# A change to a kernel

A Trainium2 kernel in raw Bass. Each change is traced through the code before it is run; then its result is given, and at the end why.

## The inputs

From the reference program:

~~~python
kernel_name = 'mk_decoder_preln_d1_seqx_r4_d077a1'
~~~

The reference program's inputs, by name, type and shape:

~~~text
x: float32 [8, 512, 512]
ctx_2048: float32 [8, 64, 512]
mask_BxS2_bk0: bool [8, 64]
L0_attn_slope_rate: float32 [16, 1, 1]
L0_attn_w_qkv: float32 [6144, 512]
L0_attn_w_gate: float32 [2048, 512]
L0_attn_w_out: float32 [512, 2048]
L0_attn_norm_w: float32 [2048]
L0_ffn_w_gate: float32 [1408, 512]
L0_ffn_w_up: float32 [1408, 512]
L0_ffn_w_down: float32 [512, 1408]
L0_ffn_up_reorder_index: int32 [512]
L0_ffn_down_reorder_index: int32 [1408]
~~~

## The kernel

This version passes the check below. Parts that the changes do not touch are left out, as marked.

~~~python
from contextlib import ExitStack
import numpy as np
import concourse.bass as bass
from concourse import mybir
P = 128
ALU = mybir.AluOpType
ACT = mybir.ActivationFunctionType
AX = mybir.AxisListType.X
F32 = mybir.dt.float32
F32R = mybir.dt.float32r
F16 = mybir.dt.float16
BF16 = mybir.dt.bfloat16
# ... lines 13 to 22 left out
    def __init__(self, sem, base=0):
        self.sem, self.base, self.n = sem, base, 0
# ... lines 25 to 28 left out
    def wait(self, eng, back=0):
# ... lines 30 to 54 left out
def layer(nc, x, ctx, ctx_t, pad_mask, slope, w_qkv1, w_qkv2, w_gate, w_out, norm_w, f_gate, f_up, f_down,
          up_idx, down_idx, out):
    B, S, D = x.shape
# ... lines 58 to 60 left out
    with ExitStack() as top:
        c = Shared()
        c.ident = top.enter_context(nc.sbuf_tensor("ident", [P, P], F32))
# ... lines 64 to 66 left out
        c.bank = [top.enter_context(nc.psum_tensor(f"bank{i}", [P, 512], F32)) for i in range(8)]
        constants(nc, c, slope, decay_dram)
        attention(nc, c, x, w_qkv1, w_qkv2, w_gate, w_out, norm_w, decay_dram, x1_dram)
        F = f_gate.shape[0]
# ... lines 71 to 74 left out
        c.up_sc = top.enter_context(nc.sbuf_tensor("up_sc", [P, F], F32))
# ... lines 76 to 83 left out
def scope(nc, stage):
    c = ExitStack()
    return (c, lambda name, shape, dt=F32: c.enter_context(nc.sbuf_tensor(f"{stage}_{name}", shape, dt)),
            lambda name: c.enter_context(nc.semaphore(f"{stage}_{name}")))
def prime(nc, semaphores):
    with nc.Block() as block:
        @block.sync
        def _(sp):
            for s in semaphores:
                sp.sem_inc(s, 1)
def constants(nc, c, slope, decay_dram):
    NH, _, S = decay_dram.shape
    ctx, sb, sem = scope(nc, "constants")
    with ctx:
# ... lines 98 to 109 left out
        with nc.Block() as block:
# ... lines 111 to 131 left out
            def _(act):
                act.wait_ge(s_dv, 4)
                for h in range(NH):
                    if h >= 2:
                        act.wait_ge(s_dec, h - 1)
                    nc.scalar.activation(dec_e[:, h % 2, :], dist[:, :], ACT.Exp,
                                         scale=slope_b[:, h:h + 1]).then_inc(s_exp, 1)
# ... lines 139 to 152 left out
def ffn_weights(nc, c, f_gate, f_up, f_down, up_idx, down_idx):
    F, D = f_gate.shape
    KD, KF = D // P, F // P
    FS = spans(F)
    ident, bank = c.ident, c.bank
# ... lines 158 to 160 left out
    ctx, sb, sem = scope(nc, "ffn_weights")
    with ctx:
# ... lines 163 to 184 left out
        with nc.Block() as block:
            @block.gpsimd
            def _(g):
# ... lines 188 to 201 left out
                for n, (kind, t) in enumerate(tasks):
# ... lines 203 to 216 left out
            def _(act):
                def scaled(n):
# ... lines 219 to 222 left out
                    nc.scalar.activation(v32[:, s, 0:w], w_v[:, s, 0:w], ACT.Copy,
                                         scale=w_s[:, s, 2:3]).then_inc(s_v, 1)
                    nc.scalar.activation(v_small[:, s, 0:w], w_v[:, s, 0:w], ACT.Copy,
                                         scale=w_s[:, s, 3:4]).then_inc(s_vs, 1)
                scaled(0)
                for n, (kind, t) in enumerate(tasks):
# ... lines 229 to 233 left out
                    for k in range(nb):
                        ins = nc.scalar.activation(
                            dst[:, k, t * P:(t + 1) * P],
                            bank[2 * (n % 2) + k // 8][:, (k % 8) * 64:(k % 8 + 1) * 64].bitcast(BF16),
                            ACT.Copy, scale=cnt_col[:, first + k:first + k + 1])
                    ins.then_inc(s_evac, 1)
            @block.tensor
            def _(pe):
                pe.wait_ge(s_pool, 2)
                for n in range(KD):
                    pe.wait_ge(s_hot, n + 1)
                    pe.matmul(bank[3][:, 0:D], ones16[:, :], hot[:, n % 2, 0:D], start=(n == 0),
                              stop=(n == KD - 1)).then_inc(s_cnt, 1)
                for n in range(KF):
                    pe.wait_ge(s_hot, KD + n + 1)
                    for i, (a, w) in enumerate(FS):
                        mm = pe.matmul(bank[4 + i][:, 0:w], ones16[:, :], hot[:, (KD + n) % 2, a:a + w],
                                       start=(n == 0), stop=(n == KF - 1))
                    mm.then_inc(s_cnt, 1)
                for n in range(KD + KF):
                    pe.wait_ge(s_dv, 3 + 2 * (1 + len(FS)))
# ... lines 255 to 257 left out
                    pe.transpose(bank[n % 2][:, 0:P], src, ident[:, :]).then_inc(s_turn, 1)
                for n, (kind, t) in enumerate(tasks):
# ... lines 260 to 263 left out
                    for k in range(KF if kind == "d" else KD):
                        mm = pe.transpose(bank[2 * (n % 2) + k // 8][:, (k % 8) * 64:(k % 8 + 1) * 64].bitcast(BF16),
# ... lines 266 to 270 left out
                    pe.matmul(bank[6 + n % 2][:, 0:P], c.ones[:, :], diag[:, n % 2, :], start=True,
                              stop=True).then_inc(s_spread, 1)
            @block.vector
            def _(v):
# ... lines 275 to 288 left out
                def spread(n):
                    kind, t = tasks[n]
                    v.wait_ge(s_spread, n + 1)
                    dst = {"g": c.gate_sc, "u": c.up_sc, "d": c.down_sc}[kind][:, t * P:(t + 1) * P]
                    if kind == "u":
                        v.tensor_tensor(dst, bank[6 + n % 2][:, 0:P], down_named[:, t * P:(t + 1) * P],
                                        ALU.mult).then_inc(s_scale, 1)
                    else:
                        v.tensor_copy(dst, bank[6 + n % 2][:, 0:P]).then_inc(s_scale, 1)
# ... lines 298 to 310 left out
                for named, cnt, parts in ((c.up_named, up_cnt, [(3, 0, D)]),
                                          (down_named, down_cnt, [(4 + i, a, w) for i, (a, w) in enumerate(FS)])):
                    for b, a, w in parts:
                        st.did(v.tensor_scalar(named[:, a:a + w], bank[b][:, 0:w], 1.0, None, ALU.min))
                        st.did(v.tensor_scalar(cnt[:, a:a + w], bank[b][:, 0:w], -(2.0 ** 18), None, ALU.mult))
                for n in range(KD + KF):
                    v.wait_ge(s_turn, n + 1)
                    v.tensor_copy(cnt_col[:, n:n + 1], bank[n % 2][:, 0:1]).then_inc(s_col, 1)
# ... lines 319 to 337 left out
def attention(nc, c, x, w_qkv1, w_qkv2, w_gate, w_out, norm_w, decay_dram, x1_dram):
    B, S, D = x.shape
    NH = decay_dram.shape[0]
    KD, KT, NP = D // P, S // P, NH // 2
    assert KD == 4 and KT == 4
    ident, bank = c.ident, c.bank
    ctx, sb, sem = scope(nc, "attention")
    with ctx:
# ... lines 346 to 351 left out
        raw = [sb(f"raw{i}", [P, n]) for i, n in enumerate(WN)]
        wh = [sb(f"w_hi{i}", [P, n], F32R) for i, n in enumerate(WN)]
        wl = [sb(f"w_lo{i}", [P, n], F32R) for i, n in enumerate(WN)]
# ... lines 355 to 369 left out
        W, Y = bank[0:4], bank[4:8]
# ... lines 371 to 379 left out
        s_q, s_k, s_v = sem("q_summed"), sem("k_summed"), sem("v_summed")
        s_s, s_g, s_o, s_op = sem("scores_summed"), sem("gate_summed"), sem("o_summed"), sem("y_added")
# ... lines 382 to 390 left out
        s_ssum, s_fin, s_sread = sem("squares_summed"), sem("batch_end_steps"), sem("sum_of_squares_read")
        s_x1, s_x1out = sem("x1_ready"), sem("x1_stored")
        LN_STEPS, FIN_STEPS = 2 * KT + 2 + 13, 13
        prime(nc, [s_normed, *s_wh, *s_wl, *s_mask, s_x1, s_ssum, s_op, s_acc, s_qm, s_km, s_vm, s_o, s_og, s_sq,
                   s_gate, s_ogl, s_x1out, s_xt, s_ln, s_sread])
        PASSES = [(0, 0), (0, 1), (1, 0)]
        with nc.Block() as block:
# ... lines 398 to 451 left out
            def _(act):
# ... lines 453 to 470 left out
                def slot(pair, j, last, after=None):
                    n = pair * 2 + j
                    for i, (a, e) in enumerate(((0, 512), (512, 896), (896, 1408))):
# ... lines 474 to 476 left out
                    sig(gate[:, :], W[3][:, :], s_g, n, s_og, s_gate)
# ... lines 478 to 480 left out
                    if not last:
                        sig(sig_q[:, :], W[0][:, :], s_q, n + 1, s_qm, s_sigq)
                    if j == 1:
                        act.wait_ge(s_g, n + 1)
# ... lines 485 to 488 left out
                    if last:
                        x_hi(after)
                    if not last:
# ... lines 492 to 505 left out
                def batch(b, first):
                    sig(sig_q[:, :], W[0][:, :], s_q, b * NH, s_qm, s_sigq)
# ... lines 508 to 523 left out
            def _(pe):
                def head_rows(dst, i, col):
                    for k in range(KD):
                        for n, (a, b) in enumerate(PASSES):
# ... lines 528 to 533 left out
                def values(pair):
                    for t in range(KT):
                        for k in range(KD):
                            for n, (a, b) in enumerate(PASSES):
# ... lines 538 to 551 left out
                def slot(pair, j, last, after=None):
# ... lines 553 to 557 left out
                    for t in range(KT):
# ... lines 559 to 563 left out
                        for i, (a, b) in enumerate(PASSES):
# ... lines 565 to 569 left out
                    head_rows(W[3][:, :], 2, j * P).then_inc(s_g, 1)
                    if not last:
                        wait_part(1 if j == 0 else 0, pair + j)
                        pe.wait_ge(s_mask[j], pair * 3 + 1 + 1)
                        head_rows(W[0][:, :], 1 if j == 0 else 0, 0).then_inc(s_q, 1)
# ... lines 575 to 578 left out
                    for t in range(KT):
                        for i, (a, b) in enumerate(PASSES):
# ... lines 581 to 585 left out
                    if not last:
# ... lines 587 to 596 left out
                    for t in range(KT):
                        for i, (a, b) in enumerate(PASSES):
# ... lines 599 to 602 left out
                with pe.Fori(0, B) as b:
# ... lines 604 to 606 left out
                    head_rows(W[0][:, :], 0, 0).then_inc(s_q, 1)
# ... lines 608 to 626 left out
            def _(v):
# ... lines 628 to 675 left out
                def slot(pair, j, last, after=None):
# ... lines 677 to 687 left out
                    for i, (a, e) in enumerate(((0, 512), (512, 896), (896, 1408))):
                        v.wait_ge(s_sh, n * 3 + i + 1)
                        v.tensor_tensor(sl[:, a:e], sf[:, a:e], sh[:, a:e].bitcast(F32), ALU.subtract).then_inc(s_sl, 1)
                    if not last:
# ... lines 692 to 703 left out
                    if not last:
                        if j == 1:
                            values(pair + 1)
                        keys(n + 1)
                    else:
                        x_lo(after)
                v.memset(sf[:, OFF[3]:OFF[3] + P], 0.0).then_inc(s_fin, 1)
                v.wait_ge(s_nw, 16)
                norm_scales(0)
                norm(0)
                x_lo(0)
                with v.Fori(0, B) as b:
                    queries(b * NH)
                    keys(b * NH, W[1])
                    values(b * NP)
                    with v.Fori(0, NP - 1) as p:
                        nw_of = lambda pair, j: nw[:, bass.ds(p * 2 + j, 1)]
                        for j in range(2):
                            slot(b * NP + p, j, False)
                    nw_of = lambda pair, j: nw[:, NH - 2 + j:NH - 1 + j]
                    slot(b * NP + (NP - 1), 0, False)
                    norm_scales(b + 1)
                    slot(b * NP + (NP - 1), 1, True, b + 1)
                    st = Steps(s_fin, b * FIN_STEPS + 1)
                    v.wait_ge(s_ssum, b + 1 + 1)
                    v.tensor_copy(sm[:, 4, :], W[1][:, :].rearrange("p (t c) -> p t c", c=P)[:, :, 0]
                                  ).then_inc(s_sread, 1)
                    v.wait_ge(s_sread, b + 1 + 1)
                    rsqrt(v, st, sm[:, 5, :], sm[:, 4, :], sm[:, 6, :], sm[:, 7, :], float(NH * P), RMS_EPS)
                    st.wait(v)
                    assert st.n == FIN_STEPS
                    v.wait_ge(s_op, b * NH + NH + 1)
                    v.wait_ge(s_xres, b * 16 + 16)
                    v.wait_ge(s_x1out, b * 16 + 1)
                    for t in range(KT):
                        v.scalar_tensor_tensor(out=x1[:, t, :], in0=Y[t][:, :], scalar=sm[:, 5, t:t + 1],
                                               in1=x_res[:, t, :], op0=ALU.mult, op1=ALU.add).then_inc(s_x1, 1)
def tail(nc, c, ctx_rows, ctx_t, pad_mask, x1_dram, out):
    B, S, D = x1_dram.shape
    M = ctx_rows.shape[1]
    F = c.gate_sc.shape[1]
    KD, KT, KF = D // P, S // P, F // P
    T = B * KT
    FS = spans(F)
    out_tiles = out.rearrange("b (t p) d -> (b t) p d", p=P)
    NF = len(FS)
    assert NF % 2 == 1 and KT % 4 == 0 and KT == 4
    bank, ident = c.bank, c.ident
    ctx, sb, sem = scope(nc, "tail")
    with ctx:
        x1, x2 = sb("x1", [P, KT, D]), sb("x2", [P, KT, D])
        h, hT = sb("h", [P, D]), sb("hT", [P, KD, P])
        mem, memT = sb("mem", [P, B, D]), sb("memT", [P, B, KD, P])
        mk8 = sb("mk8", [P, B * M // 4], I32)
        mk, mneg, any_mk = sb("mk", [P, B * M]), sb("mneg", [P, B * M]), sb("any_mk", [P, B])
        stats, mv = sb("stats", [P, 2, 6]), sb("mv", [P, 2, 2])
        nr, rs, nb = sb("newton", [P, 4, 2]), sb("rstd", [P, 2]), sb("neg_mean_rstd", [P, 2])
        rx, sy = sb("rx", [P, 12]), sb("sy", [P, 2])
        kf = sb("kf", [P, 4, 2])
        sx, st_ = sb("sx", [P, 2]), sb("st", [P, 2])
        sc, pr, pT = sb("sc", [P, M]), sb("pr", [P, P]), sb("pT", [P, P])
        sxm = sb("softmax", [P, 8])
        xm, xv, xs = sb("xm", [P, D]), sb("xv", [P, D]), sb("xs", [P, D])
        xmag, xsum = sb("xmag", [P, D], U32), sb("xsum", [P, D])
        q16, qT = sb("q16", [P, D], BF16), sb("qT", [P, KD, P], BF16)
        g_, u_, sg, t_ = sb("g", [P, F]), sb("u", [P, F]), sb("sig", [P, F]), sb("t", [P, F])
        tv, ts_ = sb("tv", [P, F]), sb("ts", [P, F])
        tmag, tsum = sb("tmag", [P, F], U32), sb("tsum", [P, F])
        t16, tT = sb("t16", [P, F], BF16), sb("tT", [P, KF, P], BF16)
        yo = sb("yo", [P, 2, D])
        x3 = sb("x3", [P, 2, D])
        s_memT, s_mem, s_mask, s_pad, s_k = sem("memT_landed"), sem("mem_landed"), sem("mask_landed"), sem("pads_cleared"), sem("constants_ready")
        s_masks = sem("masks_ready")
        s_ld = [sem(f"x1_{t}_landed") for t in range(KT)]
        s_out = [sem(f"out{i}_stored") for i in range(2)]
        s_ln2, s_h, s_hs = sem("norm2_steps"), sem("h_ready"), sem("h_scale_ready")
        s_rstd, s_rs, s_sx, s_nb = sem("rstd_steps"), sem("rstd_ready"), sem("gate_up_scale_ready"), sem("bias_steps")
        s_hT, s_hTc, s_sc = sem("h_turned"), sem("h_turned_copied"), sem("scores_summed")
        s_soft, s_max, s_exp = sem("softmax_steps"), sem("max_ready"), sem("exp_ready")
        s_pT, s_pTc, s_rd = sem("p_turned"), sem("p_turned_copied"), sem("readout_summed")
        s_den, s_x2 = sem("denominator_steps"), sem("x2_ready")
        s_ln3, s_xr = sem("norm3_steps"), sem("x_scale_ready")
# ... lines 786 to 798 stand in the diff
        def batches(eng, step):
            for t in range(KT):
                step(t, t, 0, True, False)
            with eng.Fori(1, B - 1) as b:
                for t in range(KT):
                    step(b * KT + t, t, b, False, False)
            for t in range(KT):
                step((B - 1) * KT + t, t, B - 1, False, True)
        with nc.Block() as block:
            @block.sync
            def _(sp):
                def load(t, b):
                    sp.dma_start(x1[:, t, :], x1_dram[b, t * P:(t + 1) * P, :]).then_inc(s_ld[t], 16)
                def step(n, t, b, first, last):
                    if not last or t + 3 < KT:
                        sp.wait_ge(s_x2, n + 1)
                        load((t + 3) % KT, b + (t + 3) // KT)
                    if not first or t > 1:
                        store(n - 2, t)
                def store(n, t):
                    sp.wait_ge(s_fin, n + 2)
                    sp.dma_start(out_tiles[n], x3[:, t % 2, :]).then_inc(s_out[t % 2], 16)
                sp.dma_start(mk8[:, :], pad_mask.rearrange("b m -> () (b m)").to_broadcast([P, B * M // 4])
                             ).then_inc(s_mask, 16)
                for t in range(3):
                    load(t, 0)
                sp.wait_ge(s_pad, 3)
                for b in range(B):
                    sp.dma_start(memT[:, b, :, 0:M], ctx_t[b].rearrange("(k p) m -> p k m", p=P)).then_inc(s_memT, 16)
                sp.dma_start(mem[0:M, :, :], ctx_rows.rearrange("b m d -> m b d")).then_inc(s_mem, 16)
                batches(sp, step)
                store(T - 2, KT - 2)
                store(T - 1, KT - 1)
                for q in s_out:
                    sp.wait_ge(q, 16 * T // 2 + 1)
            @block.gpsimd
# ... lines 835 to 844 stand in the diff
                    g.wait_ge(s_yo, n + 2)
                    g.wait_ge(s_out[t % 2], (n - t % 2) * 8 + 1)
                    g.tensor_tensor(x3[:, t % 2, :], yo[:, t % 2, :], x2[:, t, :], ALU.add).then_inc(s_fin, 1)
                def rstd(n3, n2):
                    calls = n2 if n2 is not None else n3 + 2
                    lo, hi = 0 if n2 is not None else 1, 2 if n3 is not None else 1
                    base = calls * RSTD + 1
                    x, xh, y, a = (nr[:, k, lo:hi] for k in range(4))
                    eps, half, three, minus = (kf[:, k, lo:hi] for k in range(4))
                    if n2 is not None:
                        g.wait_ge(s_ln2, n2 * 3 + 4)
                    if n3 is not None:
                        g.wait_ge(s_ln3, n3 * 3 + 4)
                    g.wait_ge(s_rs, calls + 1)
                    def did(n, ins):
                        ins.then_inc(s_rstd, 1)
                        g.wait_ge(s_rstd, base + n + 1)
                    did(0, g.tensor_tensor(x, mv[:, lo:hi, 1], eps, ALU.add))
                    did(1, g.tensor_tensor(xh, x, half, ALU.mult))
                    did(2, g.tensor_tensor(y, x, half, ALU.pow))
                    did(3, g.tensor_tensor(a, y, y, ALU.mult))
                    did(4, g.tensor_tensor(a, a, xh, ALU.mult))
                    did(5, g.tensor_tensor(a, a, three, ALU.add))
                    if n2 is not None:
                        g.wait_ge(s_h, n2 + 1)
                    if n3 is not None:
                        g.wait_ge(s_sx, n3 + 1)
                    g.tensor_tensor(rs[:, lo:hi], y, a, ALU.mult).then_inc(s_rs, 1)
                    if n2 is not None:
                        g.wait_ge(s_rs, calls + 2)
                        g.tensor_tensor(nb[:, 1:2], mv[:, 0, 0:1], rs[:, 0:1], ALU.mult).then_inc(s_nb, 1)
                        g.wait_ge(s_nb, n2 + 2)
                        g.tensor_tensor(nb[:, 0:1], nb[:, 1:2], minus[:, 0:1], ALU.mult).then_inc(s_hs, 1)
                def step(n, t, b, first, last):
                    if not last or t + 1 < KT:
                        rstd(n + 1, n + 3 if not last or t + 3 < KT else None)
                    silu_up(n)
                    if not first or t > 1:
                        finish(n - 2, (t + 2) % KT)
                g.memset(mem[:, :, :], 0.0).then_inc(s_pad, 1)
                g.memset(memT[:, :, :, :], 0.0).then_inc(s_pad, 1)
                g.memset(pr[:, :], 0.0).then_inc(s_pad, 1)
                for k, value in enumerate((LN_EPS, -0.5, 1.5, -1.0)):
                    g.memset(kf[:, k, :], value).then_inc(s_k, 1)
                g.wait_ge(s_k, 4)
                rstd(None, 0)
                rstd(None, 1)
                rstd(0, 2)
                batches(g, step)
                finish(T - 2, KT - 2)
                finish(T - 1, KT - 1)
            @block.scalar
            def _(act):
                def exp(n):
                    act.wait_ge(s_max, n + 2)
                    act.wait_ge(s_pT, n + 1)
                    nc.scalar.activation(pr[:, 0:M], sc[:, :], ACT.Exp, bias=sxm[:, 1:2],
                                         accum_out=sxm[:, 2:3]).then_inc(s_exp, 1)
                    act.wait_ge(s_pT, n + 2)
                    act.wait_ge(s_rd, n + 1)
                    nc.scalar.copy(pT[:, :], bank[5][:, 0:P]).then_inc(s_pTc, 1)
                def x_scaled(n):
                    act.wait_ge(s_xr, 2 * n + 3)
                    act.wait_ge(s_q, n + 1)
                    nc.scalar.activation(xv[:, :], xm[:, :], ACT.Copy, scale=rx[:, 6:7]).then_inc(s_xv, 1)
                    nc.scalar.activation(xs[:, :], xm[:, :], ACT.Copy, scale=rx[:, 7:8]).then_inc(s_xs, 1)
                def normed(n, t):
                    act.wait_ge(s_hs, n + 2)
                    act.wait_ge(s_hT, n + 1)
                    nc.scalar.activation(h[:, :], x1[:, t, :], ACT.Identity, bias=nb[:, 0:1],
                                         scale=rs[:, 0:1]).then_inc(s_h, 1)
                def h_turned(n):
                    act.wait_ge(s_hT, n + 2)
                    act.wait_ge(s_sc, n + 1)
                    nc.scalar.copy(hT[:, :, :], bank[4][:, :].rearrange("p (k i) -> p k i", i=P)).then_inc(s_hTc, 1)
                def x_turned(n):
                    act.wait_ge(s_qT, n + 2)
                    act.wait_ge(s_gu, n * 2 * NF + 1)
                    nc.scalar.copy(qT[:, :, :], bank[4][:, 0:KD * P // 2].bitcast(BF16)
                                   .rearrange("p (k i) -> p k i", i=P)).then_inc(s_qTc, 1)
                def t_turned(n):
                    act.wait_ge(s_y, n + 1)
                    for i in range(2):
                        k = min(8, KF - 8 * i)
# ... lines 929 to 936 stand in the diff
                def t_scaled(n):
                    act.wait_ge(s_tscale, 2 * n + 3)
                    act.wait_ge(s_tq, n + 1)
# ... lines 940 to 952 stand in the diff
                        x_turned(n + 1)
                    if not first or t > 0:
                        t_turned(n - 1)
                    t_scaled(n)
                act.wait_ge(s_pad, 3)
                normed(0, 0)
                h_turned(0)
                exp(0)
                normed(1, 1)
                h_turned(1)
                normed(2, 2)
                x_scaled(0)
                x_turned(0)
                exp(1)
                h_turned(2)
                batches(act, step)
                t_turned(T - 1)
            @block.tensor
            def _(pe):
                def scores(n, b):
                    pe.wait_ge(s_h, n + 2)
                    for k in range(KD):
                        mm = pe.transpose(bank[4][:, k * P:(k + 1) * P], h[:, k * P:(k + 1) * P], ident[:, :])
                    mm.then_inc(s_hT, 1)
                    pe.wait_ge(s_hTc, n + 2)
                    for k in range(KD):
                        mm = pe.matmul(bank[5][:, 0:P], hT[:, k, :], of_batch(memT, b, k), start=(k == 0),
                                       stop=(k == KD - 1))
                    mm.then_inc(s_sc, 1)
                def of_batch(m, b, k):
                    return m[:, b, k, :] if isinstance(b, int) else \
                        m[:, bass.ds(b, 1), k, :].rearrange("p o m -> p (o m)")
                def readout(n, b):
                    pe.wait_ge(s_exp, n + 2)
                    pe.transpose(bank[5][:, 0:P], pr[:, :], ident[:, :]).then_inc(s_pT, 1)
                    pe.wait_ge(s_pTc, n + 2)
                    pe.wait_ge(s_x2, n + 1)
                    rhs = mem[:, b, :] if isinstance(b, int) else \
                        mem[:, bass.ds(b, 1), :].rearrange("p o m -> p (o m)")
                    pe.matmul(bank[7][:, :], pT[:, :], rhs, start=True, stop=True).then_inc(s_rd, 1)
                def turn_x(n):
                    pe.wait_ge(s_q, n + 2)
                    for k in range(KD):
                        mm = pe.transpose(bank[4][:, k * 64:(k + 1) * 64].bitcast(BF16), q16[:, k * P:(k + 1) * P],
                                          c.ident_bf[:, :])
                    mm.then_inc(s_qT, 1)
                    pe.wait_ge(s_qTc, n + 2)
                def gate_up(n, t, chunks):
                    for i in chunks:
# ... lines 1002 to 1007 stand in the diff
                                mm = pe.matmul(bank[2 * j + m][:, 0:w], qT[:, k, :], wT[:, k, a:a + w],
                                               start=(k == 0), stop=(k == KD - 1))
                            mm.then_inc(s_gu, 1)
                def down(n):
                    pe.wait_ge(s_tq, n + 2)
                    for k in range(KF):
                        if k == 8:
                            mm.then_inc(s_tT, 1)
                            pe.wait_ge(s_yo, n + 1)
                        mm = pe.transpose(bank[4 + 2 * (k // 8)][:, (k % 8) * 64:(k % 8 + 1) * 64].bitcast(BF16),
                                          t16[:, k * P:(k + 1) * P], c.ident_bf[:, :])
                    mm.then_inc(s_tT, 1)
                    pe.wait_ge(s_tTc, n * 2 + 3)
                    for k in range(KF):
                        mm = pe.matmul(bank[6][:, :], tT[:, k, :], c.downT[:, k, :], start=(k == 0), stop=(k == KF - 1))
                    mm.then_inc(s_y, 1)
                def step(n, t, b, first, last):
                    gate_up(n, t, range(2, NF))
                    if not last or t + 2 < KT:
                        readout(n + 2, b + (t + 2) // KT)
                    if not last or t + 3 < KT:
                        scores(n + 3, b + (t + 3) // KT)
                    if not last or t + 1 < KT:
                        turn_x(n + 1)
                        gate_up(n + 1, (t + 1) % KT, range(2))
                    if not first or t > 0:
                        down(n - 1)
                pe.wait_ge(s_pad, 3)
                pe.wait_ge(s_memT, 16 * B)
                pe.wait_ge(s_mem, 16)
                scores(0, 0)
                readout(0, 0)
                scores(1, 0)
                turn_x(0)
                gate_up(0, 0, range(2))
                readout(1, 0)
                scores(2, 0)
                batches(pe, step)
                down(T - 1)
            @block.vector
            def _(v):
                def wait_did(s, ins, base, n):
                    ins.then_inc(s, 1)
                    v.wait_ge(s, base + n + 1)
                def norms(n3, n2, t, b):
                    parts = [(0, n2, s_ln2, x1, t)] * (n2 is not None) + [(1, n3, s_ln3, x2, (t - 2) % KT)] * (n3 is not None)
                    if n2 is not None:
                        v.wait_ge(s_ld[t], b * 16 + 16)
                    v.wait_ge(s_rs, (n2 if n2 is not None else n3 + 2) + 1)
                    if n2 is not None:
                        v.wait_ge(s_hs, n2 + 1)
                    for i, n, s, x, slot in parts:
                        v.bn_stats(stats[:, i, :], x[:, slot, :]).then_inc(s, 1)
                    for i, n, s, x, slot in parts:
                        v.wait_ge(s, n * 3 + 2)
                        v.tensor_copy(rx[:, 8 + i:9 + i], stats[:, i, 0:1]).then_inc(s, 1)
                    for i, n, s, x, slot in parts:
                        v.bn_aggr(mv[:, i, :], stats[:, i, :]).then_inc(s, 1)
                    if n3 is not None:
                        v.wait_ge(s_ln3, n3 * 3 + 4)
                        v.wait_ge(s_xs, n3 + 1)
                        v.scalar_tensor_tensor(out=xm[:, :], in0=x2[:, (t - 2) % KT, :], scalar=mv[:, 1, 0:1],
                                               in1=c.up_named[:, :], op0=ALU.subtract, op1=ALU.mult).then_inc(s_xm, 1)
                def x_scale(n):
                    v.wait_ge(s_xm, n + 1)
                    xr = n * 2 + 1
                    wait_did(s_xrs, v.tensor_reduce(rx[:, 4:5], xm[:, :], AX, ALU.max, apply_absolute_value=True), xr, 0)
                    wait_did(s_xrs, v.reciprocal(rx[:, 5:6], rx[:, 4:5]), xr, 1)
                    v.tensor_scalar(rx[:, 6:7], rx[:, 5:6], FP8_MAX, None, ALU.mult).then_inc(s_xr, 1)
# ... lines 1077 to 1082 stand in the diff
                    base = n * 3 + 1
                    col = bass.ts(b, M)
                    v.wait_ge(s_sc, n + 2)
                    v.wait_ge(s_exp, n + 1)
                    wait_did(s_soft, v.scalar_tensor_tensor(out=sc[:, :], in0=bank[5][:, 0:M], scalar=float(D) ** -0.5,
                                                            in1=mk[:, col], op0=ALU.mult, op1=ALU.mult), base, 0)
                    wait_did(s_soft, v.tensor_tensor(sc[:, :], sc[:, :], mneg[:, col], ALU.add), base, 1)
                    wait_did(s_soft, v.tensor_reduce(sxm[:, 0:1], sc[:, :], AX, ALU.max), base, 2)
                    v.tensor_scalar(sxm[:, 1:2], sxm[:, 0:1], -1.0, None, ALU.mult).then_inc(s_max, 1)
                def denominator(n, b):
                    base = n * 2 + 1
                    v.wait_ge(s_exp, n + 2)
                    wait_did(s_den, v.reciprocal(sxm[:, 3:4], sxm[:, 2:3]), base, 0)
                    wait_did(s_den, v.tensor_tensor(sxm[:, 4:5], sxm[:, 3:4], any_mk[:, bass.ds(b, 1)], ALU.mult),
                             base, 1)
                def add_readout(n, t):
                    v.wait_ge(s_rd, n + 2)
                    v.wait_ge(s_fin, n - 4 + 2) if not (isinstance(n, int) and n < 4) else None
                    v.scalar_tensor_tensor(out=x2[:, t, :], in0=bank[7][:, :], scalar=sxm[:, 4:5], in1=x1[:, t, :],
                                           op0=ALU.mult, op1=ALU.add).then_inc(s_x2, 1)
                    v.wait_ge(s_x2, n + 2)
                def x_round(n):
                    v.wait_ge(s_xv, n + 2)
                    v.wait_ge(s_xs, n + 2)
# ... lines 1107 to 1122 stand in the diff
                    v.wait_ge(s_ts, n + 1)
                    wait_did(s_tr, v.tensor_reduce(rx[:, 9:10], t_[:, :], AX, ALU.max, apply_absolute_value=True),
                             base, 0)
                    wait_did(s_tr, v.reciprocal(rx[:, 10:11], rx[:, 9:10]), base, 1)
                    v.tensor_scalar(st_[:, 0:1], rx[:, 10:11], FP8_MAX, None, ALU.mult).then_inc(s_tscale, 1)
                    v.tensor_scalar(st_[:, 1:2], rx[:, 10:11], FP8_MAX * SMALL, None, ALU.mult).then_inc(s_tscale, 1)
                    v.tensor_scalar(sy[:, t % 2:t % 2 + 1], rx[:, 9:10], -4.0 / (SMALL * FP8_MAX), None,
                                    ALU.mult).then_inc(s_ysc, 1)
                def t_round(n):
                    v.wait_ge(s_tv, n + 2)
                    v.wait_ge(s_ts, n + 2)
                    v.wait_ge(s_tT, n * 2 + 1)
                    v.wait_ge(s_tq, n + 1)
                    round_e4m3(v, s_tround, n * 2 + 1, tv[:, :], ts_[:, :], tmag[:, :], tsum[:, :], t16[:, :], s_tq)
                def y_scaled(n, t):
                    v.wait_ge(s_y, n + 2)
                    v.wait_ge(s_ysc, n + 1)
                    if not (isinstance(n, int) and n < 2):
                        v.wait_ge(s_fin, n)
                    v.scalar_tensor_tensor(out=yo[:, t % 2, :], in0=bank[6][:, :], scalar=sy[:, t % 2:t % 2 + 1],
                                           in1=c.down_sc[:, :], op0=ALU.mult, op1=ALU.mult).then_inc(s_yo, 1)
                def step(n, t, b, first, last):
                    if not last or t + 1 < KT:
                        add_readout(n + 1, (t + 1) % KT)
                    if not last or t + 2 < KT:
# ... lines 1148 to 1156 stand in the diff
                        y_scaled(n - 2, (t + 2) % KT)
                    if not last or t + 1 < KT:
                        x_round(n + 1)
                        gate_up_scale(n + 1)
                    if not first or t > 0:
                        t_round(n - 1)
                    t_scale(n, t)
                v.wait_ge(s_mask, 16)
                v.tensor_copy(mk[:, :], mk8[:, :].bitcast(U8)).then_inc(s_masks, 1)
                v.wait_ge(s_masks, 1)
                v.tensor_scalar(mneg[:, :], mk[:, :], -1.0, NEG, ALU.add, ALU.mult).then_inc(s_masks, 1)
                v.tensor_reduce(any_mk[:, :], mk[:, :].rearrange("p (b m) -> p b m", m=M), AX, ALU.max
                                ).then_inc(s_masks, 1)
                v.wait_ge(s_masks, 3)
                norms(None, 0, 0, 0)
                softmax(0, 0)
                norms(None, 1, 1, 0)
                denominator(0, 0)
                add_readout(0, 0)
                norms(0, 2, 2, 0)
                x_scale(0)
                x_round(0)
                gate_up_scale(0)
                softmax(1, 0)
                denominator(1, 0)
                batches(v, step)
                y_scaled(T - 2, KT - 2)
                t_round(T - 1)
                y_scaled(T - 1, KT - 1)
def kernel(x, ctx_2048, mask_BxS2_bk0, L0_attn_slope_rate, L0_attn_w_qkv, L0_attn_w_gate, L0_attn_w_out,
           L0_attn_norm_w, L0_ffn_w_gate, L0_ffn_w_up, L0_ffn_w_down, L0_ffn_up_reorder_index,
           L0_ffn_down_reorder_index):
    import concourse.bacc as bacc
    from concourse.bass_utils import run_bass_kernel_spmd
    x, ctx = np.asarray(x), np.asarray(ctx_2048)
    D = x.shape[2]
    NH = np.asarray(L0_attn_slope_rate).shape[0]
    KD, NP = D // P, NH // 2
    wq = np.asarray(L0_attn_w_qkv).reshape(NP, 2, 3, P, KD, P)
    wq = wq.transpose(0, 5, 4, 1, 2, 3)
    part0 = np.stack([wq[:, :, :, 0, 0], wq[:, :, :, 0, 1], wq[:, :, :, 0, 2], wq[:, :, :, 1, 2]], axis=3)
    part1 = np.stack([wq[:, :, :, 1, 0], wq[:, :, :, 1, 1]], axis=3)
    gates = np.asarray(L0_attn_w_gate).reshape(NP, 2 * P, KD, P).transpose(0, 3, 2, 1)
    outs = np.asarray(L0_attn_w_out).reshape(D, NP, 2, P).transpose(1, 3, 2, 0)
    arrays = {
        "x": x,
        "ctx": ctx,
        "ctx_t": ctx.transpose(0, 2, 1),
        "pad_mask": np.ascontiguousarray(mask_BxS2_bk0).view(np.int32),
        "slope": np.asarray(L0_attn_slope_rate).reshape(1, NH),
        "w_part0": part0.reshape(NP, P, -1),
        "w_part1": part1.reshape(NP, P, -1),
        "w_gates": gates.reshape(NP, P, -1),
        "w_outs": outs.reshape(NP, P, -1),
        "norm_w": np.asarray(L0_attn_norm_w).reshape(NH, P).T,
        "f_gate": np.asarray(L0_ffn_w_gate),
        "f_up": np.asarray(L0_ffn_w_up),
        "f_down": np.asarray(L0_ffn_w_down),
        "up_idx": np.asarray(L0_ffn_up_reorder_index).reshape(-1, P).T,
        "down_idx": np.asarray(L0_ffn_down_reorder_index).reshape(-1, P).T,
    }
    arrays = {f"in_{k}": np.ascontiguousarray(a) for k, a in arrays.items()}
    nc = bacc.Bacc("TRN2", target_bir_lowering=False, num_devices=1)
    args = [nc.dram_tensor(k, a.shape, mybir.dt.from_np(a.dtype), kind="ExternalInput").ap()
            for k, a in arrays.items()]
    out = nc.dram_tensor("out", x.shape, F32, kind="ExternalOutput").ap()
    layer(nc, *args, out)
    r = run_bass_kernel_spmd(nc, [arrays], core_ids=[0])
    return r.results[0]["out"]
~~~

## The check

Each version is built for the chip and then run in the instruction-level simulator with its race detector on. The run must end, and the outputs must be finite and agree with the reference within bounds. A version can fail by a data race, a semaphore race, a deadlock, NaN or inf, wrong values, a read of memory that it has not written, or a refusal by the build. The simulator fills memory that was never written with NaN and refuses most reads of bytes that still belong to an earlier tile. The race detector takes semaphore waits and drains, with what follows from them, as order. Queue order serves between TensorE's matmuls and transposes, except in the row-tile case below; on another engine it does not order a compute instruction's write after an earlier compute instruction's read, whatever the distance. It also counts as data races, when nothing orders them, two engines on one PSUM bank and 32-partition quadrant, reads included; two matmuls from different row tiles of one tiling mode into one bank and quadrant; and two Pool instructions in which different Q7 cores both read or both write the same 16 partitions, the cores being counted from each operand's start partition. A wait on an engine's compute instruction covers its earlier compute instructions. Most reads of SBUF or PSUM bytes last written under another tensor's name are refused, padding included.

## Change 1, to the kernel above

~~~diff
--- before.py
+++ after.py
@@ -786,13 +786,13 @@
         s_xv, s_xs, s_xround, s_q = sem("x_scaled"), sem("x_scaled_small"), sem("x_rounding"), sem("x_quantised")
         s_qT, s_qTc, s_gu = sem("x_turned"), sem("x_turned_copied"), sem("gate_up_summed")
         s_g, s_u, s_sig = sem("g_ready"), sem("u_ready"), sem("g_sigmoid")
-        s_gs, s_t = sem("silu_ready"), sem("t_ready")
+        s_gs, s_us, s_t = sem("silu_ready"), sem("up_scaled"), sem("t_ready")
         s_tr, s_tscale = sem("t_scale_steps"), sem("t_scale_ready")
         s_tv, s_ts, s_tround, s_tq = sem("t_scaled"), sem("t_scaled_small"), sem("t_rounding"), sem("t_quantised")
         s_tT, s_tTc, s_y = sem("t_turned"), sem("t_turned_copied"), sem("down_summed")
         s_yo, s_fin, s_ysc = sem("y_scaled"), sem("out_ready"), sem("y_scale_ready")
         s_xm, s_xrs = sem("x_centred"), sem("x_scale_steps")
-        prime(nc, [s_x2, s_fin, s_hT, s_hTc, s_pT, s_pTc, s_qT, s_rd, s_q, s_gs, s_t, s_sig, s_tTc, s_tT, s_tv, s_ts,
+        prime(nc, [s_x2, s_fin, s_hT, s_hTc, s_pT, s_pTc, s_qT, s_rd, s_q, s_gs, s_us, s_t, s_sig, s_tTc, s_tT, s_tv, s_ts,
                    s_xv, s_xs, s_yo, s_sc, s_exp, s_g, s_u, s_max, s_tq, *s_out, s_gu, s_y, s_ln2, s_soft, s_den,
                    s_ln3, s_tr, s_rstd, s_h, s_rs, s_sx, s_hs, s_nb, s_xround, s_tround, s_qTc, s_xr, s_tscale, s_xrs])
         RSTD = 6
@@ -835,10 +835,12 @@
             def _(g):
                 def silu_up(n):
                     for i, (a, w) in enumerate(FS):
+                        g.wait_ge(s_u, n * NF + i + 2)
+                        g.tensor_tensor(u_[:, a:a + w], u_[:, a:a + w], c.up_sc[:, a:a + w], ALU.mult).then_inc(s_us, 1)
                         g.wait_ge(s_sig, n * NF + i + 2)
                         g.tensor_tensor(g_[:, a:a + w], g_[:, a:a + w], sg[:, a:a + w], ALU.mult).then_inc(s_gs, 1)
+                        g.wait_ge(s_us, n * NF + i + 2)
                         g.wait_ge(s_gs, n * NF + i + 2)
-                        g.wait_ge(s_u, n * NF + i + 2)
                         g.wait_ge(s_ts, n + 1)
                         g.tensor_tensor(t_[:, a:a + w], g_[:, a:a + w], u_[:, a:a + w], ALU.mult).then_inc(s_t, 1)
                 def finish(n, t):
@@ -929,8 +931,17 @@
                         act.wait_ge(s_tT, n * 2 + i + 2)
                         nc.scalar.copy(tT[:, 8 * i:8 * i + k, :], bank[4 + 2 * i][:, 0:k * P // 2].bitcast(BF16)
                                        .rearrange("p (k i) -> p k i", i=P)).then_inc(s_tTc, 1)
-                def sigmoids(n):
-                    for i, (a, w) in enumerate(FS):
+                def up(n, t, chunks):
+                    for i in chunks:
+                        a, w = FS[i]
+                        act.wait_ge(s_gu, n * 2 * NF + 2 * i + 3)
+                        act.wait_ge(s_t, n * NF + 1)
+                        act.wait_ge(s_sx, n + 2)
+                        nc.scalar.activation(u_[:, a:a + w], bank[2 * ((t * NF + i) % 2) + 1][:, 0:w], ACT.Copy,
+                                             scale=sx[:, 0:1]).then_inc(s_u, 1)
+                def sigmoids(n, chunks):
+                    for i in chunks:
+                        a, w = FS[i]
                         act.wait_ge(s_g, n * NF + i + 2)
                         act.wait_ge(s_gs, n * NF + 1)
                         nc.scalar.activation(sg[:, a:a + w], g_[:, a:a + w], ACT.Sigmoid).then_inc(s_sig, 1)
@@ -940,13 +951,16 @@
                     nc.scalar.activation(tv[:, :], t_[:, :], ACT.Copy, scale=st_[:, 0:1]).then_inc(s_tv, 1)
                     nc.scalar.activation(ts_[:, :], t_[:, :], ACT.Copy, scale=st_[:, 1:2]).then_inc(s_ts, 1)
                 def step(n, t, b, first, last):
+                    up(n, t, range(2))
                     if not last or t + 2 < KT:
                         exp(n + 2)
+                    if not last or t + 1 < KT:
+                        x_scaled(n + 1)
                     if not last or t + 3 < KT:
                         normed(n + 3, (t + 3) % KT)
-                    sigmoids(n)
-                    if not last or t + 1 < KT:
-                        x_scaled(n + 1)
+                    sigmoids(n, range(2))
+                    up(n, t, range(2, NF))
+                    sigmoids(n, range(2, NF))
                     if not last or t + 3 < KT:
                         h_turned(n + 3)
                     if not last or t + 1 < KT:
@@ -1002,6 +1016,7 @@
                         a, w = FS[i]
                         j = (t * NF + i) % 2
                         if not (isinstance(n, int) and n * NF + i < 2):
+                            pe.wait_ge(s_g, n * NF + i)
                             pe.wait_ge(s_u, n * NF + i)
                         for m, wT in enumerate((c.gateT, c.upT)):
                             for k in range(KD):
@@ -1077,6 +1092,7 @@
                     v.tensor_scalar(rx[:, 7:8], rx[:, 5:6], FP8_MAX * SMALL, None, ALU.mult).then_inc(s_xr, 1)
                 def gate_up_scale(n):
                     v.wait_ge(s_rs, n + 2 + 2)
+                    v.wait_ge(s_u, n * NF + 1)
                     v.tensor_scalar(sx[:, 0:1], rx[:, 4:5], rs[:, 1:2], -4.0 / (SMALL * FP8_MAX),
                                     ALU.mult, ALU.mult).then_inc(s_sx, 1)
                 def softmax(n, b):
@@ -1107,16 +1123,14 @@
                     v.wait_ge(s_qT, n + 1)
                     v.wait_ge(s_q, n + 1)
                     round_e4m3(v, s_xround, n * 2 + 1, xv[:, :], xs[:, :], xmag[:, :], xsum[:, :], q16[:, :], s_q)
-                def scaled_gate_up(n, t):
+                def scaled_gate(n, t):
                     for i, (a, w) in enumerate(FS):
                         j = (t * NF + i) % 2
-                        v.wait_ge(s_gu, n * 2 * NF + 2 * i + 3)
+                        v.wait_ge(s_gu, n * 2 * NF + 2 * i + 2)
                         v.wait_ge(s_t, n * NF + 1)
                         v.wait_ge(s_sx, n + 2)
                         v.scalar_tensor_tensor(out=g_[:, a:a + w], in0=bank[2 * j][:, 0:w], scalar=sx[:, 0:1],
                                                in1=c.gate_sc[:, a:a + w], op0=ALU.mult, op1=ALU.mult).then_inc(s_g, 1)
-                        v.scalar_tensor_tensor(out=u_[:, a:a + w], in0=bank[2 * j + 1][:, 0:w], scalar=sx[:, 0:1],
-                                               in1=c.up_sc[:, a:a + w], op0=ALU.mult, op1=ALU.mult).then_inc(s_u, 1)
                 def t_scale(n, t):
                     base = n * 2 + 1
                     v.wait_ge(s_t, n * NF + NF + 1)
@@ -1148,9 +1162,8 @@
                         softmax(n + 2, b + (t + 2) // KT)
                     if not last or t + 1 < KT:
                         norms(n + 1, n + 3 if not last or t + 3 < KT else None, (t + 3) % KT, b + (t + 3) // KT)
-                    scaled_gate_up(n, t)
-                    if not last or t + 1 < KT:
                         x_scale(n + 1)
+                    scaled_gate(n, t)
                     if not last or t + 2 < KT:
                         denominator(n + 2, b + (t + 2) // KT)
                     if not first or t > 1:
~~~

### Trace

**Step 1. Hunks in order.**
- Semaphore `s_us` ("up_scaled") is added and primed to 1. No SBUF or PSUM tensor is added.
- Pool `silu_up` gains an in-place multiply of `u_` by `c.up_sc`, with waits on `s_u` and `s_us`.
- ACT gains `up`: PSUM bank `2j+1` to `u_`, scale `sx[:, 0:1]`, increments `s_u`. `sigmoids` takes chunk ranges.
- ACT `step` is reordered: `up(0,1)`, `exp`, `x_scaled`, `normed`, `sigmoids(0,1)`, `up(2..)`, `sigmoids(2..)`.
- PE `gate_up` additionally waits on `s_g`.
- DVE `gate_up_scale` waits on `s_u`.
- DVE `scaled_gate` keeps only the gate half and waits on `s_gu` at `2i+2`.
- DVE `x_scale(n+1)` moves ahead of `scaled_gate(n)`.

**Step 2. Size of NF.** `spans` is left out. `down` uses banks `4 + 2*(k//8)` and `t_turned` has two halves, so KF is at most 16 and F at most 2048. Each chunk fits a 512-column bank and `NF % 2 == 1`. With ordinary spans of up to 512 and `range(2)` in use, NF = 3. The number matters in step 7.

**Step 3. `s_gu` counts.** The prime gives 1, and each chunk adds one increment after gate and one after up. For n=0, i=0 gate is done at 2 and up at 3. `scaled_gate` waits 0+0+2=2 and `up` waits 3. For n=5, i=2: before the chunk the value is 1+30+4=35, gate gives 36 and up 37. The waits are 30+4+2=36 and 30+4+3=37. While DVE reads bank 2j, PE may write bank 2j+1, which is a different bank. ACT reads 2j+1 and DVE 2j, again disjoint. The counts agree.

**Step 4. Bank reuse by PE.** Chunk index m=n*NF+i reuses the banks of m-2. The waits are `s_g >= m` and `s_u >= m`; with the prime, m means m-1 chunks are done, so indices 0..m-2. Both readers, DVE for gate and ACT for up, are thus covered. For m=2 the value 2 means chunk 0 is done. Bank parity uses `t*NF+i`; KT*NF=12 is even, so it continues across batches. Dropping the new `s_g` wait would have mattered, but it is printed.

**Step 5. Buffer `u_`.** Could ACT overwrite it before Pool has finished? `up` waits `s_t >= n*NF+1`, which is the prime plus all chunks of steps 0..n-1, so the last product has read `u_`. Pool's multiply waits `s_u >= n*NF+i+2`, so ACT has written chunk i. The product waits `s_us >= n*NF+i+2`, exactly Pool's own increment for this chunk, which the Trainium skill (GPSIMD engine reference) asks for only across cores; here all operands start at partition 0 anyway. For n=0 the values are 2, 3, 4. Pool's later write of `u_` in step n+1 follows ACT's `s_u`, itself behind `s_t`. No gap is left. `c.up_sc` is SBUF and was filled by DVE in the earlier block of `ffn_weights`. The code between blocks relies on the same boundary for `c.gate_sc`; the block's exit code is not printed.

**Step 6. `sx`.** It is now read by two engines. DVE writes n's value in `gate_up_scale(n)` after `s_u >= n*NF+1`, so ACT's three reads of n-1 have ended; at n=0 this is 1, met by the prime. DVE's own reads in `scaled_gate(n)` precede `gate_up_scale(n+1)`. Queue order is not enough, but `denominator(n+2)` has `wait_did` on a later DVE instruction, and where it is absent `x_round(n+1)` follows scaled values. Its `round_e4m3` body is not shown; there the `s_u` wait also helps: `up` of chunk 2 needs `s_gu`, and PE's chunk 2 needs `s_g` of chunk 0 only. For the last batch at t=2, does anything cover chunks 1 and 2? `y_scaled(n-2)` does not wait on DVE's own latest work beyond `s_ysc`. `round_e4m3` takes a step semaphore `s_xround` with base `n*2+1`, so two of its steps are counted and dependent on DVE itself; these are later than the reads, and a wait on them covers the reads. The passing version had this same pair of accesses at this same distance, with the helper unchanged. ACT's read is after `s_sx >= n+2`, the prime plus n+1 writes.

**Step 7. Cycles.** In step n, ACT starts with `up(n, 0..1)`. It needs PE's `gate_up(n, 0..1)` from step n-1, `s_t` of n-1 and `s_sx`. ACT's `t_scaled(n-1)` already required `s_tscale`, hence the last two. PE's chunk 1 of n needs chunk 2 of n-1, finished by then. Next `exp(n+2)` waits `s_pT >= n+4`, from PE's `readout(n+2)`, which stands behind `gate_up(n, 2)`. That needs `s_g` and `s_u` at n*3+2, chunk 0 of each. `s_u` is already given. For `s_g`, DVE must get past `add_readout(n+1)`, `softmax(n+2)`, `norms` and `x_scale(n+1)`. These wait on readout n+1, scores n+2, exp n+1, `s_rs >= n+4`, `s_hs >= n+4`, `s_xs >= n+2` and `s_fin >= n-1`, all from step n-1 or earlier, and on the load of tile n+3, which SP issues once `s_x2 >= n+1` and `s_fin >= n-1` hold. So no cycle at NF=3; NF=5 would have made one through chunk 4.
`x_scaled(n+1)` waits `s_xr = 2n+5`, given by the moved `x_scale(n+1)` before `scaled_gate`. Without that move it would still be reachable. `normed(n+3)` needs Pool `rstd(n+1, n+3)`, which needs DVE `norms` and `s_sx >= n+2`. `gate_up_scale(n+1)` needs `up(n,2)`: ACT reaches it after `sigmoids(0,1)`, which need `s_g` and the `s_gs` of step n-1. `x_round(n+1)` before it needs `x_scaled(n+1)`, already issued ahead of it. Steps t=1 to t=3 of the last batch drop terms only; the prologue has an order of its own. The chain drains.

**Step 8. `x_scale` earlier.** It writes `rx[:, 4:8]`. `rx[:, 4:5]` was read by `gate_up_scale(n)` in the preceding step; `t_scale(n-1)` has `wait_did` after it. At n=0 the prologue's `softmax(1, 0)` has them. ACT's reads of `rx[:, 6:8]` by `x_scaled(n)` end before `norms` passes `s_xs >= n3+1 = n+2`. `xv` and `xs` are rewritten after `s_q >= n+2`, when `x_round(n)` is done.

**Step 9. `g_`, `sg`, legality, values.** `g_` is rewritten after `s_t >= n*NF+1`, past its sigmoid and Pool reads. `sg` waits `s_gs`. ACT reads fp32 PSUM with a [P,1] scale, which the Trainium skill (ScalarE page) allows. Pool touches SBUF only. The value is psum·sx·up_sc in the old order, so results match closely.

**Step 10. Weighing.** No fault was found. The riskiest new access is ACT's read of `sx` against DVE's rewrite, closed by `v.wait_ge(s_u, n * NF + 1)`. The riskiest ordering is `exp` ahead of `up(2..)`, closed by `up(n, t, range(2))` standing first with NF=3. The remaining doubt lies in `spans` and `round_e4m3`, both unseen. The forecast is a pass.

Verdict before the run: it passes the check (chance of passing: 88 in 100).

### Result

The version passed the check.

## Why change 1 passed

A near version failed with a data race:

~~~text
RaceCondition: Single-core race (core 0)
WRITE(tail_sx) without proper synchronization with prior op READ(tail_sx) which is Activation instruction #1550, but this WRITE is only synchronized with Activation instructions through #1546.
Prior Instruction I-4518 : ACT Activation wait:S[tail_gate_up_scale_ready]>=2 out=[dt.float32@tail_u_set+1024:[[1408, 128], [1, 384]]] in=[dt.float32@bank1_set:[[512, 128], [1, 384]], 0, dt.float32@tail_sx_set:[[2, 128], [1, 1]], 0] func=ActivationFunctionType.Copy  update:S[tail_u_ready]++1
[cut]
~~~

From that version to this one:

~~~diff
--- before.py
+++ after.py
@@ -1093,4 +1093,5 @@
                 def gate_up_scale(n):
                     v.wait_ge(s_rs, n + 2 + 2)
+                    v.wait_ge(s_u, n * NF + 1)
                     v.tensor_scalar(sx[:, 0:1], rx[:, 4:5], rs[:, 1:2], -4.0 / (SMALL * FP8_MAX),
                                     ALU.mult, ALU.mult).then_inc(s_sx, 1)
~~~

The change gives `sx[:, 0:1]` a second reader. `up` on ACT uses it as `scale=sx[:, 0:1]`, while DVE rewrites it in `gate_up_scale`. ACT issues `up(n, t, range(2, NF))` after `x_scaled(n+1)`, `normed(n+3)` and two sigmoids. The waits of `x_round(n+1)` on `s_xv` and `s_xs` therefore reach only as far as `x_scaled(n+1)`.

The near version shows exactly that. Instruction #1550 writes `tail_u_set+1024` with width 384, so it is chunk 2, and its wait `>=2` makes n=0. The rewrite was synchronized only through #1546. Counting back over `up` chunk 2, two sigmoids and `normed` gives 1550, 1549, 1548 and 1547, so #1546 is the second activation of `x_scaled(1)`. The writer is likely `gate_up_scale(1)`; the message names only the tensor.

The one line that differs, `v.wait_ge(s_u, n * NF + 1)`, asks for 1*3+1 = 4 there: the prime plus three chunks, #1550 included. The rule that an unordered write after a read is a race comes from the check and the message.

The wait closes no cycle. `up(n, 2)` needs PE's chunk 2, which needs only chunk 0 of `s_g` and `s_u`, and DVE has issued `scaled_gate(n)` before it waits.

On a chip. No chip run of this version is shown, and a pass in the simulator leaves that open.

The trace in hindsight. The forecast was right. Step 6 decided it: it found the `sx` rewrite and closed it with the `s_u` wait, and step 10 named it as the riskiest access. Step 7 rightly found no cycle at NF=3, and the message's offset 1024 and width 384 confirm three chunks.

Step 6 is false in "The passing version had this same pair of accesses at this same distance". There `x_scale(n + 1)` stood between `scaled_gate_up(n, t)` and `gate_up_scale(n + 1)`, and its two `wait_did` calls on `s_xrs` covered DVE's earlier reads. The change moves it ahead of them. In the last batch at t=2 `denominator` is absent too. The `s_u` wait still covers DVE's reads for chunks 0 and 1, since ACT's sigmoids of those chunks wait on `s_g` before `up(n, 2)`. The order for the read of chunk 2 rests on the left-out `round_e4m3`; the pass settles this doubt for the checker. Step 2 rested on the left-out `spans`.

To carry over. When work moves to another engine, list the small scalar operands it now reads there, and check that each rewrite waits for that engine's last read, not merely for an earlier instruction in its queue. When a block is moved, check also which same-engine waits it took away from between a read and a rewrite.
